# Filler matmuls placed in the TensorEngine stream to keep its clock up during pipeline fill and drain

A Trainium2 kernel in raw Bass, reviewed for correctness before it was run.

## The reference

~~~python
import numpy as np
import jax
import jax.numpy as jnp
def _softmax(x, axis=-1):
    return jax.nn.softmax(x, axis=axis)
def _gelu(x):
    return jax.nn.gelu(x, approximate=True)
def _silu(x):
    return jax.nn.silu(x)
def _sigmoid(x):
    return jax.nn.sigmoid(x)
def _layernorm(x, axis=-1, eps=1e-05):
    m = jnp.mean(x, axis=axis, keepdims=True)
    v = jnp.var(x, axis=axis, keepdims=True)
    return (x - m) / jnp.sqrt(v + eps)
def _scatter_add(tgt, idx, src, axis=0):
    return tgt.at[idx].add(src)
def _segment_sum(src, seg, n):
    return jax.ops.segment_sum(src, seg, n)
kernel_name = 'mk_audio_tower_d1_tok_audfeat256_r4_dcadad'
def setup_inputs(seed: int=0):
    np.random.seed(seed)
    _w = jnp.asarray
    def _rec_inputs():
        import jax
        import jax.numpy as jnp
        _rk = jax.random.key(seed)
        x = 7.22013e-05 + 1.00017 * jax.random.normal(jax.random.fold_in(_rk, 1), (32, 256, 128), jnp.float32)
        return x
    x = _rec_inputs()
    def _L0_tok_setup():
        import jax, jax.numpy as jnp
        import numpy as np
        FILTER_SIZE = 8
        INPUT_DIM = 128
        KERNEL_SIZE = 64
        key = jax.random.key(seed)
        k1, k2, k3, k4 = jax.random.split(key, 4)
        user_batch = jax.random.normal(k1, (32, 512, INPUT_DIM), dtype=jnp.float32)
        filt = jax.random.uniform(k2, (FILTER_SIZE, INPUT_DIM), dtype=jnp.float32)
        W_k = jax.random.uniform(k3, (FILTER_SIZE * INPUT_DIM, KERNEL_SIZE), dtype=jnp.float32)
        b_k = jax.random.uniform(k4, (KERNEL_SIZE,), dtype=jnp.float32)
        return {'user_batch': user_batch, 'filt': filt, 'W_k': W_k, 'b_k': b_k}
    _L0_tok_all = _L0_tok_setup()
    _L0_tok_in = {k: v for k, v in _L0_tok_all.items() if k in ('filt', 'W_k', 'b_k')}
    del _L0_tok_all
    def _L0_attn_setup():
        import jax, jax.numpy as jnp
        import numpy as np
        import math
        B, S, D = (4, 1024, 64)
        key = jax.random.key(seed)
        ks = jax.random.split(key, 9)
        s = 1.0 / math.sqrt(D)
        return {'src': jax.random.normal(ks[0], (B, S, D), dtype=jnp.float32), 'Wq': jax.random.normal(ks[1], (D, D), dtype=jnp.float32) * s, 'bq': jax.random.normal(ks[2], (D,), dtype=jnp.float32) * s, 'Wk': jax.random.normal(ks[3], (D, D), dtype=jnp.float32) * s, 'bk': jax.random.normal(ks[4], (D,), dtype=jnp.float32) * s, 'Wv': jax.random.normal(ks[5], (D, D), dtype=jnp.float32) * s, 'bv': jax.random.normal(ks[6], (D,), dtype=jnp.float32) * s, 'Wo': jax.random.normal(ks[7], (D, D), dtype=jnp.float32) * s, 'bo': jax.random.normal(ks[8], (D,), dtype=jnp.float32) * s}
    _L0_attn_all = _L0_attn_setup()
    _L0_attn_in = {k: v for k, v in _L0_attn_all.items() if k in ('Wq', 'bq', 'Wk', 'bk', 'Wv', 'bv', 'Wo', 'bo')}
    del _L0_attn_all
    def _L0_ffn_setup():
        import jax, jax.numpy as jnp
        import numpy as np
        D_MODEL = 64
        EXPERT_DIM = 128
        NUM_EXPERTS = 8
        TOP_K = 2
        SEQ_LEN = 512
        BATCH = 2
        key = jax.random.key(seed)
        ks = jax.random.split(key, 8)
        s = 0.02
        x = jax.random.normal(ks[0], (SEQ_LEN, BATCH, D_MODEL), dtype=jnp.float32)
        Wg = jax.random.normal(ks[1], (D_MODEL, NUM_EXPERTS), dtype=jnp.float32) * s
        bg = jax.random.normal(ks[2], (NUM_EXPERTS,), dtype=jnp.float32) * s
        bias = jnp.zeros((NUM_EXPERTS,), dtype=jnp.float32)
        W1 = jax.random.normal(ks[3], (NUM_EXPERTS, D_MODEL, EXPERT_DIM), dtype=jnp.float32) * s
        b1 = jax.random.normal(ks[4], (NUM_EXPERTS, EXPERT_DIM), dtype=jnp.float32) * s
        W2 = jax.random.normal(ks[5], (NUM_EXPERTS, EXPERT_DIM, D_MODEL), dtype=jnp.float32) * s
        b2 = jax.random.normal(ks[6], (NUM_EXPERTS, D_MODEL), dtype=jnp.float32) * s
        return {'x': x, 'Wg': Wg, 'bg': bg, 'bias': bias, 'W1': W1, 'b1': b1, 'W2': W2, 'b2': b2}
    _L0_ffn_all = _L0_ffn_setup()
    _L0_ffn_in = {k: v for k, v in _L0_ffn_all.items() if k in ('Wg', 'bg', 'bias', 'W1', 'b1', 'W2', 'b2')}
    del _L0_ffn_all
    return {'x': x, 'L0_tok_filt': _L0_tok_in['filt'], 'L0_tok_W_k': _L0_tok_in['W_k'], 'L0_tok_b_k': _L0_tok_in['b_k'], 'L0_attn_Wq': _L0_attn_in['Wq'], 'L0_attn_bq': _L0_attn_in['bq'], 'L0_attn_Wk': _L0_attn_in['Wk'], 'L0_attn_bk': _L0_attn_in['bk'], 'L0_attn_Wv': _L0_attn_in['Wv'], 'L0_attn_bv': _L0_attn_in['bv'], 'L0_attn_Wo': _L0_attn_in['Wo'], 'L0_attn_bo': _L0_attn_in['bo'], 'L0_ffn_Wg': _L0_ffn_in['Wg'], 'L0_ffn_bg': _L0_ffn_in['bg'], 'L0_ffn_bias': _L0_ffn_in['bias'], 'L0_ffn_W1': _L0_ffn_in['W1'], 'L0_ffn_b1': _L0_ffn_in['b1'], 'L0_ffn_W2': _L0_ffn_in['W2'], 'L0_ffn_b2': _L0_ffn_in['b2']}
def reference(x, L0_tok_filt, L0_tok_W_k, L0_tok_b_k, L0_attn_Wq, L0_attn_bq, L0_attn_Wk, L0_attn_bk, L0_attn_Wv, L0_attn_bv, L0_attn_Wo, L0_attn_bo, L0_ffn_Wg, L0_ffn_bg, L0_ffn_bias, L0_ffn_W1, L0_ffn_b1, L0_ffn_W2, L0_ffn_b2):
    import jax
    import jax.numpy as jnp
    def _L0_tok_ref(user_batch, filt, W_k, b_k):
        import jax, jax.numpy as jnp
        import numpy as np
        FILTER_SIZE = 8
        INPUT_DIM = 128
        KERNEL_SIZE = 64
        B, L, D = user_batch.shape
        F = filt.shape[0]
        n_win = L - F
        idx = jnp.arange(n_win)[:, None] + jnp.arange(F)[None, :]
        windows = user_batch[:, idx, :]
        W = W_k.reshape(F, D, -1)
        out = jnp.einsum('blfd,fd,fdk->blk', windows, filt, W)
        return jax.nn.relu(out + b_k)
    def _L0_attn_ref(src, Wq, bq, Wk, bk, Wv, bv, Wo, bo):
        import jax, jax.numpy as jnp
        import numpy as np
        import math
        B, S, D = (4, 1024, 64)
        q = src @ Wq.T + bq
        k = src @ Wk.T + bk
        v = src @ Wv.T + bv
        row_mask = (q[:, :, 0] != 0) & (k[:, :, 0] != 0)
        mask = row_mask[:, :, None]
        scale = 1.0 / math.sqrt(D)
        scores = jnp.einsum('bid,bjd->bij', q, k) * scale
        scores = jnp.where(mask, scores, jnp.float32(-1000000000.0))
        prob = jax.nn.softmax(scores, axis=-1)
        prob = jnp.where(mask, prob, 0.0)
        out = jnp.einsum('bij,bjd->bid', prob, v)
        return out @ Wo.T + bo
    def _L0_ffn_ref(x, Wg, bg, bias, W1, b1, W2, b2):
        import jax, jax.numpy as jnp
        import numpy as np
        D_MODEL = 64
        EXPERT_DIM = 128
        NUM_EXPERTS = 8
        TOP_K = 2
        SEQ_LEN = 512
        BATCH = 2
        x_flat = x.reshape(-1, D_MODEL)
        gate_logits = x_flat @ Wg + bg + bias
        topk_vals, topk_idx = jax.lax.top_k(gate_logits, TOP_K)
        topk_w = jax.nn.softmax(topk_vals, axis=-1)
        combine = (jax.nn.one_hot(topk_idx, NUM_EXPERTS, dtype=x.dtype) * topk_w[..., None]).sum(axis=1)
        h = jax.nn.relu(jnp.einsum('td,edh->teh', x_flat, W1) + b1)
        y = jnp.einsum('teh,ehd->ted', h, W2) + b2
        out = jnp.einsum('ted,te->td', y, combine)
        return out.reshape(x.shape)
    h = _L0_tok_ref(x, L0_tok_filt, L0_tok_W_k, L0_tok_b_k)
    h = h + _L0_attn_ref(_layernorm(h, axis=-1), L0_attn_Wq, L0_attn_bq, L0_attn_Wk, L0_attn_bk, L0_attn_Wv, L0_attn_bv, L0_attn_Wo, L0_attn_bo)
    h = h + _L0_ffn_ref(_layernorm(h, axis=-1), L0_ffn_Wg, L0_ffn_bg, L0_ffn_bias, L0_ffn_W1, L0_ffn_b1, L0_ffn_W2, L0_ffn_b2)
    return h
_drawn_inputs = setup_inputs
def setup_inputs(seed=0):
    import zlib
    import numpy as np
    out = dict(_drawn_inputs(seed))
    spreads = {'L0_ffn_bias': (0.0, 0.8)}
    factors = {'L0_attn_Wq': 3.194,
     'L0_attn_bq': 8.0,
     'L0_attn_Wk': 3.243,
     'L0_attn_bk': 64.0,
     'L0_attn_Wv': 2.801,
     'L0_attn_bv': 2.908,
     'L0_attn_bo': 3.864,
     'L0_ffn_Wg': 8.0,
     'L0_ffn_bg': 22.538,
     'L0_ffn_W1': 8.0,
     'L0_ffn_b1': 24.531,
     'L0_ffn_W2': 8.0,
     'L0_ffn_b2': 31.624}
    for name, (base, spread) in spreads.items():
        noise = np.random.default_rng([zlib.crc32(name.encode()), seed]).standard_normal(out[name].shape)
        drawn = base * np.exp(spread * noise) if base else spread * noise
        out[name] = jnp.asarray(drawn.astype(out[name].dtype))
    for name, factor in factors.items():
        out[name] = (out[name] * factor).astype(out[name].dtype)
    return out
~~~

## The kernel before

This version passed the check below.

Parts that the change does not touch are left out, as marked.

~~~python
from contextlib import ExitStack
import numpy as np
import concourse.bass as bass
from concourse import mybir
F32 = mybir.dt.float32
F32R = mybir.dt.float32r
U32 = mybir.dt.uint32
ALU = mybir.AluOpType
ACT = mybir.ActivationFunctionType
AX = mybir.AxisListType
SEQS, LEN, DIN = 32, 256, 128
TAPS, D = 8, 64
WIN = LEN - TAPS
HALF = WIN // 2
PAIR = 2
GROUPS = SEQS // PAIR
TOK = PAIR * WIN
EXPERTS, HID = 8, 128
EPAIRS = EXPERTS // 2
CHUNKS = 2 * PAIR
VCOLS = PAIR * D + 4
EPS = 1e-5
EXP_LN_SET = 6
KSCALE = D ** -0.5
HTAPS = TAPS // 2
SPAN = WIN + HTAPS
C_BTOK, C_BQ, C_BK, C_BO, C_B1, C_B2, C_FILT, C_BV = 0, 1, 2, 3, 4, 12, 16, 24
NCOLS = 25
R_BG, R_BIAS, R_QK0, R_IOTA = 0, 32, 64, 68
NROWS = 100
K_ID, K_CENTER, K_MEAN, K_FOLD = 0, 128, 256, 384
NCONST = K_FOLD + D
def audio_tower(nc, xt, wtok, cols, const, wqk, wv, wot, rows, bdg, w1, w2, out, weights_dram):
    ctx = ExitStack()
    with ctx:
        def sb(name, shape, dt=F32):
            return ctx.enter_context(nc.sbuf_tensor(name, shape, dt))
        def bank(name):
            return ctx.enter_context(nc.psum_tensor(name, [128, 512], F32))
        def sem(name):
            return ctx.enter_context(nc.semaphore(name))
# ... lines 42 to 49 left out
        eps = sb("eps", [128, 1])
        warm = sb("warm", [128, 128])
        wqk_sb = sb("wqk_sb", [128, 2 * D])
        wqk_s = sb("wqk_s", [128, 2 * D])
# ... lines 54 to 113 left out
        total = sb("total", [128, TOK])
        bank_h = [bank("bank_h0"), bank("bank_h1")]
        bank_y = [bank("bank_y0"), bank("bank_y1")]
        bank_s = [bank("bank_s0"), bank("bank_s1")]
        bank_a = bank("bank_a")
        bank_b = bank("bank_b")
        par_conv = sem("par_conv")
        par_const = sem("par_const")
# ... lines 122 to 181 left out
        WARMUP = 12
        N_CONV, N_ATTN, N_MOE = 2, 5, 4
        TOPK = 10
# ... lines 185 to 193 left out
        def run(iteration):
            for t in range(-2, GROUPS + 2):
                iteration(t, t % 2, t + 2 < GROUPS, -1 <= t < GROUPS - 1, 0 <= t < GROUPS, 1 <= t <= GROUPS, t >= 2)
        def low_parts(eng, dst, src):
            eng.tensor_tensor(dst[D:128, 0:WIN], src[0:D, :], dst[0:D, 0:WIN].bitcast(F32), ALU.subtract)
            return eng.tensor_tensor(dst[0:D, WIN:TOK], src[D:128, :], dst[D:128, WIN:TOK].bitcast(F32),
                                     ALU.subtract)
        def add(eng, m, p):
# ... lines 202 to 210 left out
        def _(sp):
            sp.dma_start(wtok_sb[:, :, :], wtok).then_inc(par_conv, 16)
            sp.dma_start(cst[:, :], const).then_inc(par_const, 16)
            for dst, src in ((wqk_sb[0:D, :], wqk), (wqk_sb[D:128, :], wqk), (wv_sb[:, :], wv), (wot_sb[:, :], wot),
                             (row[:, :], rows)):
                sp.dma_start(dst, src).then_inc(par_attn, 16)
            for dst, src in ((w1_sb[0:D, :, :], w1), (w1_sb[D:128, :, :], w1), (w2_sb[:, :, :], w2),
                             (wg_sb[:, :], bdg)):
                sp.dma_start(dst, src).then_inc(par_moe, 16)
            def store_weights(m):
                hold(sp, ct_ready, m + 1)
# ... lines 222 to 225 left out
            def spread(m, half):
# ... lines 227 to 229 left out
                for s in range(2):
                    src = weights_dram.rearrange("(p s) t -> s p t", s=2)[s:s + 1, 2 * half:2 * half + 2, :]
                    sp.dma_start(cb[s * D:s * D + D, 2 * half:2 * half + 2, :],
                                 src.to_broadcast([D, 2, TOK])).then_inc(cb_in[half], 16)
            def iteration(t, odd, d_, c_, n_, m_, f_):
                d, c, m, f = t + 2, t + 1, t - 1, t - 2
                if d_:
                    after_hold(sp, xh_ready, d - 1)
                    after_hold(sp, xl_ready, d - 1)
                    if not (isinstance(t, int) and d == 0):
                        sp.dma_start(x_sb[odd][:, :, :], xt[d]).then_inc(x_in[odd], 16)
                if m_:
# ... lines 242 to 252 left out
            for i in range(2):
                sp.wait_ge(o_out[i], 16 * GROUPS // 2)
        @block.gpsimd
        def _(pool):
            pool.memset(eps[:, :], EPS).then_inc(set_pool, 1)
            def scale(n, b):
                pool.wait_ge(rm_ready, 2 * n + b + 1)
                pool.tensor_tensor(p_sb[b][0:HALF, :, :], p_sb[b][0:HALF, :, :],
                                   rmask[0:HALF, b, :].unsqueeze(2).to_broadcast([HALF, 2, WIN]),
                                   ALU.mult).then_inc(p_ready, 1)
            def iteration(t, odd, d_, c_, n_, m_, f_):
                d, n, m, f = t + 2, t, t - 1, t - 2
                if f_:
                    add(pool, f, 2)
                if n_:
                    scale(n, 0)
                    scale(n, 1)
# ... lines 270 to 277 left out
        def _(act):
# ... lines 279 to 283 left out
            def exps(n, b):
# ... lines 285 to 287 left out
                for i in range(2):
                    last = act.activation(p_sb[b][0:HALF, i, :], bank_s[b][0:HALF, i * WIN:(i + 1) * WIN], ACT.Exp,
                                          bias=nmax[0:HALF, b, i:i + 1], accum_out=psum_p[0:HALF, b, i:i + 1])
                last.then_inc(ex_ready, 1)
            def relu(m, e):
                p, s = e // 2, e % 2
                act.wait_ge(l1_done, 8 * m + e + 1)
                after(act, y_done, 4 * m + p - 1)
                act.activation(hid[2 * (p % 2) + s][:, :], bank_h[s][:, 0:TOK], ACT.Relu,
                               bias=col[:, C_B1 + e:C_B1 + e + 1]).then_inc(hid_ready[s], 1)
            def square(g, which, src):
# ... lines 299 to 301 left out
            def rsqrt(g, which, src, used):
# ... lines 303 to 306 left out
                act.activation(rstd[which][:, :], lnv[which][:, :], ACT.Exp, scale=-0.5).then_inc(rsd[which], 1)
            def high_parts(dst, src):
                act.activation(dst[0:D, 0:WIN], src[0:D, :], ACT.Copy)
                return act.activation(dst[D:128, WIN:TOK], src[D:128, :], ACT.Copy)
            def turned(n, b):
                act.wait_ge(pt_done, 2 * n + b + 1)
                after(act, pv_done, n)
                act.activation(pt_sb[b][0:HALF, :, :], bank_s[b][0:HALF, 0:TOK].rearrange("p (a b) -> p a b", a=2),
                               ACT.Copy).then_inc(pt_ready, 1)
            def later_taps(c):
# ... lines 317 to 321 left out
            def high_queries_keys(c):
                act.wait_ge(qk_done, c + 1)
                after(act, sc_done, 2 * c)
                act.activation(qs[0:D, :], bank_b[0:D, 0:TOK], ACT.Identity, bias=bqk[0:D, :])
                act.activation(kk[D:128, 0, :], bank_b[D:128, 0:TOK], ACT.Identity,
                               bias=bqk[D:128, :]).then_inc(qkh_ready, 1)
            act.wait_ge(par_conv, 16 * N_CONV)
            act.wait_ge(set_pool, 1)
            def iteration(t, odd, d_, c_, n_, m_, f_):
                d, c, n, m = t + 2, t + 1, t, t - 1
                if m_:
                    relu(m, 1)
                if n_:
                    exps(n, 1)
                if m_:
                    relu(m, 2)
                    relu(m, 3)
                if c_:
                    rsqrt(c, 0, bank_b, xn_ready)
                if d_:
                    act.wait_ge(x_in[odd], 8 * (d - odd) + 16)
                    after(act, conv_done, d)
                    act.activation(x_hi[:, :, :], x_sb[odd][:, :, :], ACT.Copy).then_inc(xh_ready, 1)
                if c_:
                    act.wait_ge(xn_ready, c + 1)
                    after(act, qk_done, c)
                    high_parts(ts, xn).then_inc(thi, 1)
                if n_:
                    turned(n, 0)
                    turned(n, 1)
                if m_:
                    relu(m, 4)
                if c_:
                    high_queries_keys(c)
                if n_:
                    square(n, 1, bank_s[0])
                if m_:
                    relu(m, 5)
                if n_:
                    rsqrt(n, 1, bank_s[0], xn2_ready)
                if d_:
                    later_taps(d)
                if n_:
                    act.wait_ge(xn2_ready, n + 1)
                    after(act, l1_done, 8 * (n - 1))
# ... lines 367 to 373 left out
                if m_:
                    relu(m, 7)
                if n_:
                    act.wait_ge(dlt_ready, n + 1)
                    act.activation(eg[0:HALF, :], dlt[0:HALF, :], ACT.Exp).then_inc(eg_ready, 1)
                    relu(n, 0)
                if d_:
                    square(d, 0, bank_b)
                if c_:
                    exps(c, 0)
            run(iteration)
        @block.vector
        def _(dve):
            dve.memset(warm[:, :], 0.0).then_inc(warm_ready, 1)
            dve.wait_ge(par_conv, 16 * N_CONV)
            dve.tensor_tensor(wconv[:, :, :, :], wtok_sb[:, :, :].rearrange("p (s f) k -> p f s k", s=2),
# ... lines 390 to 415 left out
            def value_weights():
                dve.wait_ge(set_pe, 1)
                for b in range(PAIR):
                    rows_b = slice(b * D, b * D + D)
                    dve.tensor_copy(wval[rows_b, b * D:b * D + D], bank_y[0][rows_b, 0:D])
                    last = dve.tensor_copy(bval[:, b * D:b * D + D], bank_y[0][:, D:2 * D])
                last.then_inc(set_dve, 1)
            def expert_parameters():
# ... lines 424 to 428 left out
            def relu(m, e):
                p, s = e // 2, e % 2
                dve.wait_ge(l1_done, 8 * m + e + 1)
                after(dve, y_done, 4 * m + p - 1)
                dve.tensor_scalar(hid[2 * (p % 2) + s][:, :], bank_h[s][:, 0:TOK],
                                  col[:, C_B1 + e:C_B1 + e + 1], 0.0, ALU.add, ALU.max).then_inc(hid_ready[s], 1)
            def weigh(m, p):
                dve.wait_ge(y_done, 4 * m + p + 1)
                dve.wait_ge(cb_in[p // 2], 32 * m + 32)
                after(dve, sum_ready, 3 * m + (-1, 0, 1, 1)[p])
                dve.scalar_tensor_tensor(out=acc[p % 2][:, :], in0=bank_y[p % 2][:, 0:TOK],
                                         scalar=col[:, C_B2 + p:C_B2 + p + 1], in1=cb[:, p, :], op0=ALU.add,
                                         op1=ALU.mult).then_inc(acc_ready, 1)
            def rowmax(n, b):
                dve.wait_ge(sc_done, 2 * n + b + 1)
                after(dve, ex_ready, 2 * n + b - 1)
                dve.tensor_reduce(nmax[0:HALF, b, :], bank_s[b][0:HALF, 0:TOK].rearrange("p (a b) -> p a b", a=2),
                                  AX.X, ALU.max, negate=True).then_inc(nmax_ready, 1)
            def recip(n, b):
                dve.wait_ge(ex_ready, 2 * n + b + 1)
# ... lines 449 to 454 left out
            T = slice(0, HALF)
# ... lines 456 to 461 left out
            def logits(m):
                dve.wait_ge(gate_done, m + 1)
                dve.tensor_tensor(lg[T, :, :].rearrange("p (b i) e -> p i b e", b=PAIR),
                                  bank_s[0][T, 0:CHUNKS * EXPERTS].rearrange("p (i b e) -> p i b e", i=2, b=PAIR),
                                  gbias[T, :].rearrange("p (i b e) -> p i b e", i=2, b=PAIR), ALU.add).then_inc(topk, 1)
            def largest(m):
# ... lines 468 to 494 left out
            def second_weight(m):
                seen(m, 8)
                dve.tensor_tensor(cw2[T, :, :], oh2[T, :, :], wide(gw2[T, :]), ALU.mult).then_inc(topk, 1)
            def both_weights(m):
                seen(m, 9)
                after(dve, ct_done, m)
                dve.tensor_tensor(cw[T, :, :].rearrange("p e j -> p j e"), cw1[T, :, :], cw2[T, :, :],
                                  ALU.add).then_inc(topk, 1)
            def both_taps(c):
                dve.wait_ge(late_ready, c + 1)
                after(dve, h_ready, c)
                for b in range(PAIR):
                    last = dve.tensor_tensor(hsum[b * D:b * D + D, :], bank_a[0:D, b * SPAN:b * SPAN + WIN],
                                             late[:, b, :], ALU.add)
                last.then_inc(hsum_ready, 1)
            def keep_weights(m):
                dve.wait_ge(ct_done, m + 1)
                after(dve, ct_stored, 16 * m)
                dve.tensor_copy(ct_sb[:, :], bank_a[0:CHUNKS * EXPERTS, WIN:WIN + HALF]).then_inc(ct_ready, 1)
            def normalise(c):
                dve.wait_ge(rsd[0], c + 1)
                after(dve, v_done, c)
                after(dve, tlo, c)
                dve.tensor_tensor(xn[:, :], bank_b[:, 0:WIN], rstd[0][:, :], ALU.mult).then_inc(xn_ready, 1)
            def normalise_2(n):
                dve.wait_ge(rsd[1], n + 1)
                after(dve, gate_done, n)
                after(dve, xlo, n)
                dve.tensor_tensor(xn2[:, :], bank_s[0][:, 0:WIN], rstd[1][:, :], ALU.mult).then_inc(xn2_ready, 1)
            def keep_values(c):
                dve.wait_ge(v_done, c + 1)
                after(dve, pv_done, c)
                dve.tensor_tensor(v_sb[0:HALF, :, :],
                                  bank_s[1][0:HALF, 0:2 * VCOLS].rearrange("p (a b) -> p a b", a=2),
                                  bval[0:HALF, :].unsqueeze(1).to_broadcast([HALF, 2, VCOLS]),
                                  ALU.add).then_inc(v_ready, 1)
            def low_queries(c):
                dve.wait_ge(qkh_ready, c + 1)
                dve.scalar_tensor_tensor(out=qs[D:128, :], in0=bank_b[0:D, 0:TOK], scalar=bqk[0:D, :],
                                         in1=qs[0:D, :].bitcast(F32), op0=ALU.add,
                                         op1=ALU.subtract).then_inc(qkl_ready, 1)
            def low_keys(c):
                dve.wait_ge(qkh_ready, c + 1)
                dve.scalar_tensor_tensor(out=kk[D:128, 1, :], in0=bank_b[D:128, 0:TOK], scalar=bqk[D:128, :],
                                         in1=kk[D:128, 0, :].bitcast(F32), op0=ALU.add,
                                         op1=ALU.subtract).then_inc(qkl_ready, 1)
            def masks(c):
                dve.wait_ge(v_ready, c + 1)
                dve.tensor_scalar(kmask[0:HALF, :, :], v_sb[0:HALF, :, 130:132], 0.0, None,
                                  ALU.not_equal).then_inc(kmask_ready, 1)
                dve.wait_ge(kmask_ready, c + 1)
                dve.scalar_tensor_tensor(out=mask[0:HALF, :, :], in0=v_sb[0:HALF, :, 128:130], scalar=0.0,
                                         in1=kmask[0:HALF, :, :], op0=ALU.not_equal,
                                         op1=ALU.mult).then_inc(mask_ready, 1)
            def iteration(t, odd, d_, c_, n_, m_, f_):
                d, c, n, m, f = t + 2, t + 1, t, t - 1, t - 2
                if f_:
                    weigh(f, 3)
                if m_:
                    keep_weights(m)
                if f_:
                    add(dve, f, 3)
                if n_:
                    recip(n, 1)
                if c_:
                    normalise(c)
                if f_:
                    dve.wait_ge(fin_done, f + 1)
                    dve.tensor_tensor(h2[odd][:, :], bank_a[:, 0:WIN], h2[odd][:, :], ALU.add).then_inc(out_ready, 1)
                if c_:
                    dve.wait_ge(thi, c + 1)
                    low_parts(dve, ts, xn).then_inc(tlo, 1)
                    if isinstance(t, int) and c == 0:
                        value_weights()
                if n_:
                    dve.wait_ge(pv_done, n + 1)
                    after(dve, o_out[odd], 8 * (n - odd))
                    dve.scalar_tensor_tensor(out=h2[odd][:, :], in0=bank_s[0][:, 0:WIN], scalar=col[:, C_BO:C_BO + 1],
                                             in1=h[odd][:, :], op0=ALU.add, op1=ALU.add).then_inc(h2_ready, 1)
                if c_:
                    low_queries(c)
                    low_keys(c)
                    if isinstance(t, int) and c == 0:
                        expert_parameters()
                if m_:
                    weigh(m, 0)
                    weigh(m, 1)
                if c_:
                    keep_values(c)
                if n_:
                    normalise_2(n)
                if c_:
                    masks(c)
                if d_:
                    both_taps(d)
                    if isinstance(t, int) and d == 0:
                        attention_parameters()
                if n_:
                    logits(n)
                    dve.wait_ge(xhi, n + 1)
                    low_parts(dve, xs[odd], xn2).then_inc(xlo, 1)
                    largest(n)
                    difference(n)
                    indices(n)
                if c_:
                    rowmax(c, 0)
                if n_:
                    denominator(n)
                if m_:
                    weigh(m, 2)
                if n_:
                    one_hot(n)
                if c_:
                    rowmax(c, 1)
                if n_:
                    weights(n)
                    second_weight(n)
                if c_:
                    recip(c, 0)
                if n_:
                    both_weights(n)
            run(iteration)
        @block.tensor
        def _(pe):
            def bounded(groups):
                return min(groups, GROUPS) if isinstance(groups, int) else groups
            def conv(c, steps):
                passes = [(w, x, j) for w, x in ((wconv_hi, x_hi), (wconv_lo, x_hi), (wconv_hi, x_lo))
                          for j in range(HTAPS)]
                for k in steps:
                    w, x, j = passes[k]
                    if k == 0:
                        pe.wait_ge(xh_ready, c + 1)
                        after(pe, hsum_ready, c)
                        after(pe, ct_ready, c - 2)
                        after(pe, out_ready, c - 3)
                    if isinstance(c, int) and c == 0 and k == HTAPS:
                        pe.wait_ge(set_conv, 3)
                    if k == 2 * HTAPS:
                        pe.wait_ge(xl_ready, c + 1)
                    last = pe.matmul(bank_a[:, 0:PAIR * SPAN].rearrange("p (a b) -> p a b", a=PAIR), w[:, j, :],
                                     x[:, :, j:j + SPAN], start=(k == 0), stop=(k == len(passes) - 1))
                if len(passes) - 1 in steps:
                    last.then_inc(conv_done, 1)
            def scores(n, b):
                pe.wait_ge(k_copied, 16 * n + 16)
                pe.wait_ge(qkl_ready, 2 * n + 2)
                if b == 0:
                    after(pe, topk, TOPK * (n - 1) + 1)
                else:
                    pe.wait_ge(v_ready, n + 1)
                for i in range(2):
                    for part in range(2):
                        last = pe.matmul(bank_s[b][0:HALF, i * WIN:(i + 1) * WIN],
                                         qs[:, b * WIN + i * HALF:b * WIN + (i + 1) * HALF],
                                         kk[:, part, b * WIN:(b + 1) * WIN], start=(part == 0), stop=(part == 1))
                last.then_inc(sc_done, 1)
            def turn_p(n, b):
                pe.wait_ge(p_ready, 2 * n + b + 1)
                for j in range(2):
                    for i in range(2):
                        at = j * WIN + i * HALF
                        last = pe.transpose(bank_s[b][0:HALF, at:at + HALF],
                                            p_sb[b][0:HALF, i, j * HALF:(j + 1) * HALF], ident[0:HALF, 0:HALF])
                last.then_inc(pt_done, 1)
            def turn_weights(m):
                pe.wait_ge(topk, TOPK * m + TOPK)
                pe.wait_ge(hsum_ready, bounded(m + 3))
                if isinstance(m, int) and m + 2 >= GROUPS:
                    pe.wait_ge(ct_ready, m)
                pe.transpose(bank_a[0:CHUNKS * EXPERTS, WIN:WIN + HALF], cw[0:HALF, :, :].rearrange("p e j -> p (e j)"),
                             ident[0:HALF, 0:HALF]).then_inc(ct_done, 1)
            def hidden(m, par, e):
                if e == 0:
                    pe.wait_ge(xhi, m + 1)
                    pe.wait_ge(xlo, m + 1)
                after(pe, hid_ready[e % 2], 4 * m + e // 2)
                pe.matmul(bank_h[e % 2][:, 0:TOK], w1_hi[:, e, :], xs[par][:, :], start=True, stop=False)
                pe.matmul(bank_h[e % 2][:, 0:TOK], w1_lo[:, e, :], xs[par][:, :], start=False,
                          stop=True).then_inc(l1_done, 1)
            def expert_out(m, p):
                pe.wait_ge(hid_ready[0], 4 * m + p + 1)
                pe.wait_ge(hid_ready[1], 4 * m + p + 1)
                after(pe, acc_ready, 4 * m + p - 1)
                for s in range(2):
                    last = pe.matmul(bank_y[p % 2][s * D:s * D + D, 0:TOK], w2_sb[:, 2 * p + s, :],
                                     hid[2 * (p % 2) + s][:, :], start=True, stop=True)
                last.then_inc(y_done, 1)
            def centre(g, which, dst, src):
                pe.matmul(dst[:, 0:WIN], center, src[:, :], start=True, stop=True).then_inc(cen[which], 1)
            def variance(g, which, dst):
                pe.wait_ge(sqr[which], g + 1)
                pe.matmul(dst[:, WIN:2 * WIN], meanof, sq[which][:, :], start=True, stop=True).then_inc(var[which], 1)
            def parameter_products():
                pe.wait_ge(par_attn, 16 * N_ATTN)
                pe.wait_ge(set_dve, 3)
                for b in range(PAIR):
                    pe.matmul(bank_y[0][b * D:b * D + D, 0:D], wv_sb[:, :], wot_sb[:, :], start=True, stop=True)
                pe.matmul(bank_y[0][:, D:2 * D], bv_wide[:, :], wot_sb[:, :], start=True, stop=True).then_inc(set_pe, 1)
            pe.wait_ge(warm_ready, 1)
            for _ in range(WARMUP):
                pe.matmul(bank_h[0][:, 0:128], warm[:, :], warm[:, :], start=True, stop=True)
            pe.wait_ge(set_conv, 2)
            def fold_halves(f):
                pe.wait_ge(sum_ready, 3 * f + 3)
                pe.wait_ge(hsum_ready, bounded(f + 4))
                pe.wait_ge(ct_ready, bounded(f + 2))
                if isinstance(f, int) and f + 3 >= GROUPS:
                    pe.wait_ge(out_ready, f)
                for b in range(PAIR):
                    last = pe.matmul(bank_a[b * D:b * D + D, 0:WIN], fold, total[:, b * WIN:(b + 1) * WIN],
                                     start=True, stop=True)
                last.then_inc(fin_done, 1)
            def first_centre(c, par):
                if isinstance(c, int) and c == 0:
                    pe.wait_ge(par_const, 16)
                pe.wait_ge(h_ready, c + 1)
                after(pe, qkl_ready, 2 * c)
                centre(c, 0, bank_b, h[par])
            def attend(n):
                pe.wait_ge(pt_ready, 2 * n + 2)
                for j in range(2):
                    for b in range(PAIR):
                        last = pe.matmul(bank_s[0][b * D:b * D + D, 0:WIN], v_sb[0:HALF, j, b * D:b * D + D],
                                         pt_sb[b][0:HALF, j, :], start=(j == 0), stop=(j == 1))
                last.then_inc(pv_done, 1)
            def queries_keys(c):
                pe.wait_ge(thi, c + 1)
                pe.wait_ge(tlo, c + 1)
                pe.matmul(bank_b[:, 0:TOK], wqk_hi[:, :], ts[:, :], start=True, stop=False)
                pe.matmul(bank_b[:, 0:TOK], wqk_lo[:, :], ts[:, :], start=False, stop=True).then_inc(qk_done, 1)
            def values(c):
                if isinstance(c, int) and c == 0:
                    pe.wait_ge(set_dve, 4)
                pe.wait_ge(xn_ready, c + 1)
                after(pe, pt_ready, 2 * c)
                for i in range(2):
                    last = pe.matmul(bank_s[1][0:HALF, i * VCOLS:(i + 1) * VCOLS], xn[:, i * HALF:(i + 1) * HALF],
                                     wval[:, :], start=True, stop=True)
                last.then_inc(v_done, 1)
            def iteration(t, odd, d_, c_, n_, m_, f_):
                d, c, n, m, f = t + 2, t + 1, t, t - 1, t - 2
                even = 1 - odd
                if c_:
                    first_centre(c, even)
                if n_:
                    scores(n, 1)
                if m_:
                    hidden(m, even, 1)
                if f_:
                    expert_out(f, 3)
                if c_:
                    variance(c, 0, bank_b)
                if m_:
                    hidden(m, even, 2)
                    hidden(m, even, 3)
                    turn_weights(m)
                    expert_out(m, 0)
                if n_:
                    turn_p(n, 0)
                if f_:
                    fold_halves(f)
                if m_:
                    expert_out(m, 1)
                if n_:
                    turn_p(n, 1)
                if m_:
                    hidden(m, even, 4)
                if d_:
                    conv(d, range(0, 2))
                if c_:
                    if isinstance(t, int) and c == 0:
                        parameter_products()
                    queries_keys(c)
                if n_:
                    attend(n)
                if d_:
                    conv(d, range(2, 4))
                if m_:
                    hidden(m, even, 5)
                if d_:
                    conv(d, range(4, 6))
                if n_:
                    pe.wait_ge(h2_ready, n + 1)
                    centre(n, 1, bank_s[0], h2[odd])
                if d_:
                    conv(d, range(6, 10))
                if n_:
                    variance(n, 1, bank_s[0])
                if c_:
                    values(c)
                if d_:
                    conv(d, range(10, 12))
                if m_:
                    hidden(m, even, 6)
                    hidden(m, even, 7)
                if n_:
                    pe.wait_ge(xn2_ready, n + 1)
                    if isinstance(t, int) and n == 0:
                        pe.wait_ge(par_moe, 16 * N_MOE)
                        pe.wait_ge(set_dve, 6)
                    for i in range(2):
                        last = pe.matmul(bank_s[0][0:HALF, i * 16:i * 16 + 16], xn2[:, i * HALF:(i + 1) * HALF],
                                         wg_sb[:, :], start=True, stop=True)
                    last.then_inc(gate_done, 1)
                if m_:
                    expert_out(m, 2)
                if c_:
                    scores(c, 0)
                if n_:
                    hidden(n, odd, 0)
            run(iteration)
def constants():
    half = np.arange(128) // D
    same = (half[:, None] == half[None, :]).astype(np.float32)
    eye = np.eye(128, dtype=np.float32)
    return np.concatenate([eye, eye - same / D, same / D, np.tile(np.eye(D, dtype=np.float32), (2, 1))],
                          axis=1).astype(np.float32)
NAMES = ("x", "L0_tok_filt", "L0_tok_W_k", "L0_tok_b_k", "L0_attn_Wq", "L0_attn_bq", "L0_attn_Wk", "L0_attn_bk",
         "L0_attn_Wv", "L0_attn_bv", "L0_attn_Wo", "L0_attn_bo", "L0_ffn_Wg", "L0_ffn_bg", "L0_ffn_bias",
         "L0_ffn_W1", "L0_ffn_b1", "L0_ffn_W2", "L0_ffn_b2")
def kernel(x, L0_tok_filt, L0_tok_W_k, L0_tok_b_k, L0_attn_Wq, L0_attn_bq, L0_attn_Wk, L0_attn_bk, L0_attn_Wv,
           L0_attn_bv, L0_attn_Wo, L0_attn_bo, L0_ffn_Wg, L0_ffn_bg, L0_ffn_bias, L0_ffn_W1, L0_ffn_b1, L0_ffn_W2,
           L0_ffn_b2):
    import concourse.bacc as bacc
    from concourse.bass_utils import run_bass_kernel_spmd
    a = {k: np.asarray(v) for k, v in zip(NAMES, (
        x, L0_tok_filt, L0_tok_W_k, L0_tok_b_k, L0_attn_Wq, L0_attn_bq, L0_attn_Wk, L0_attn_bk, L0_attn_Wv,
        L0_attn_bv, L0_attn_Wo, L0_attn_bo, L0_ffn_Wg, L0_ffn_bg, L0_ffn_bias, L0_ffn_W1, L0_ffn_b1, L0_ffn_W2,
        L0_ffn_b2))}
    def diagonal(w):
        out = np.zeros((2 * D, 2 * w.shape[1]), w.dtype)
        out[0:D, 0:w.shape[1]] = w
        out[D:, w.shape[1]:] = w
        return out
    def twice(v):
        return np.concatenate([v, v]).reshape(128, 1)
    cols = np.concatenate([
        twice(a["L0_tok_b_k"]), twice(a["L0_attn_bq"]), twice(a["L0_attn_bk"]), twice(a["L0_attn_bo"]),
        a["L0_ffn_b1"].T, a["L0_ffn_b2"].reshape(EPAIRS, 128).T, a["L0_tok_filt"].T, twice(a["L0_attn_bv"])], axis=1)
    qk0 = [a["L0_attn_bq"][0:1]] * 2 + [a["L0_attn_bk"][0:1]] * 2
    rows = np.concatenate([a["L0_ffn_bg"]] * CHUNKS + [a["L0_ffn_bias"]] * CHUNKS + qk0
                          + [np.arange(EXPERTS, dtype=np.float32)] * CHUNKS)
    arrays = {
        "xt": a["x"].reshape(GROUPS, PAIR, LEN, DIN).transpose(0, 3, 1, 2),
        "wtok": a["L0_tok_W_k"].reshape(TAPS, DIN, D).transpose(1, 0, 2),
        "cols": cols,
        "const": constants(),
        "wqk": np.concatenate([a["L0_attn_Wq"].T, a["L0_attn_Wk"].T], axis=1),
        "wv": a["L0_attn_Wv"],
        "wot": a["L0_attn_Wo"].T,
        "rows": np.tile(rows, (128, 1)),
        "bdg": diagonal(a["L0_ffn_Wg"]),
        "w1": a["L0_ffn_W1"].transpose(1, 0, 2),
        "w2": a["L0_ffn_W2"].transpose(1, 0, 2),
    }
    arrays = {k: np.ascontiguousarray(v) for k, v in arrays.items()}
    nc = bacc.Bacc("TRN2", target_bir_lowering=False, num_devices=1)
    aps = [nc.dram_tensor(k, v.shape, F32, kind="ExternalInput").ap() for k, v in arrays.items()]
    out = nc.dram_tensor("out", [GROUPS, 128, WIN], F32, kind="ExternalOutput").ap()
    weights_dram = nc.dram_tensor("weights", [EXPERTS, TOK], F32).ap()
    audio_tower(nc, *aps, out, weights_dram)
    r = run_bass_kernel_spmd(nc, [arrays], core_ids=[0])
    return r.results[0]["out"].reshape(SEQS, D, WIN).transpose(0, 2, 1)
~~~

## The change

TensorE runs at half clock after a window of little activity, and the software pipeline leaves it waiting in its first and last trips. The change turns the warm-up loop into `keep_busy(dst, count)`, which multiplies the zero tile `warm` into a PSUM bank that is idle at that moment. Small batches of these matmuls go in front of waits: into `bank_y[1]` while the pipeline fills, and into `bank_s[1]` and `bank_b` while it drains. The results are never read, so the arithmetic of the kernel is meant to stay the same.

~~~diff
--- before.py
+++ after.py
@@ -691,10 +691,12 @@
                 for b in range(PAIR):
                     pe.matmul(bank_y[0][b * D:b * D + D, 0:D], wv_sb[:, :], wot_sb[:, :], start=True, stop=True)
                 pe.matmul(bank_y[0][:, D:2 * D], bv_wide[:, :], wot_sb[:, :], start=True, stop=True).then_inc(set_pe, 1)
             pe.wait_ge(warm_ready, 1)
-            for _ in range(WARMUP):
-                pe.matmul(bank_h[0][:, 0:128], warm[:, :], warm[:, :], start=True, stop=True)
+            def keep_busy(dst, count):
+                for _ in range(count):
+                    pe.matmul(dst[:, 0:128], warm[:, :], warm[:, :], start=True, stop=True)
+            keep_busy(bank_h[0], WARMUP)
             pe.wait_ge(set_conv, 2)
             def fold_halves(f):
                 pe.wait_ge(sum_ready, 3 * f + 3)
                 pe.wait_ge(hsum_ready, bounded(f + 4))
@@ -734,29 +736,41 @@
                 last.then_inc(v_done, 1)
             def iteration(t, odd, d_, c_, n_, m_, f_):
                 d, c, n, m, f = t + 2, t + 1, t, t - 1, t - 2
                 even = 1 - odd
+                if c == 0:
+                    keep_busy(bank_y[1], 9)
                 if c_:
                     first_centre(c, even)
                 if n_:
                     scores(n, 1)
                 if m_:
                     hidden(m, even, 1)
                 if f_:
                     expert_out(f, 3)
+                if c == 0:
+                    keep_busy(bank_y[1], 2)
                 if c_:
                     variance(c, 0, bank_b)
+                if c == 0:
+                    keep_busy(bank_y[1], 6)
                 if m_:
                     hidden(m, even, 2)
                     hidden(m, even, 3)
                     turn_weights(m)
                     expert_out(m, 0)
+                if n == 0:
+                    keep_busy(bank_y[1], 7)
                 if n_:
                     turn_p(n, 0)
+                if f == GROUPS - 1:
+                    keep_busy(bank_b, 6)
                 if f_:
                     fold_halves(f)
                 if m_:
                     expert_out(m, 1)
+                if n == 0:
+                    keep_busy(bank_y[1], 2)
                 if n_:
                     turn_p(n, 1)
                 if m_:
                     hidden(m, even, 4)
@@ -764,8 +778,10 @@
                     conv(d, range(0, 2))
                 if c_:
                     if isinstance(t, int) and c == 0:
                         parameter_products()
+                    if c == 1:
+                        keep_busy(bank_y[1], 2)
                     queries_keys(c)
                 if n_:
                     attend(n)
                 if d_:
@@ -787,8 +803,10 @@
                     conv(d, range(10, 12))
                 if m_:
                     hidden(m, even, 6)
                     hidden(m, even, 7)
+                if n >= GROUPS - 2 and n_:
+                    keep_busy(bank_s[1], 5)
                 if n_:
                     pe.wait_ge(xn2_ready, n + 1)
                     if isinstance(t, int) and n == 0:
                         pe.wait_ge(par_moe, 16 * N_MOE)
@@ -796,10 +814,14 @@
                     for i in range(2):
                         last = pe.matmul(bank_s[0][0:HALF, i * 16:i * 16 + 16], xn2[:, i * HALF:(i + 1) * HALF],
                                          wg_sb[:, :], start=True, stop=True)
                     last.then_inc(gate_done, 1)
+                if m == GROUPS - 1:
+                    keep_busy(bank_b, 14)
                 if m_:
                     expert_out(m, 2)
+                if c == 0:
+                    keep_busy(bank_y[1], 9)
                 if c_:
                     scores(c, 0)
                 if n_:
                     hidden(n, odd, 0)
~~~

## The check

The check is the build for the chip, then a run in the instruction-level simulator with its race detector on. The run must end, and the outputs must be finite and agree with the reference within bounds. The ways it can end:

A. it passes
B. a data race: two accesses to the same memory (SBUF, PSUM or DRAM) that nothing orders, a PSUM bank conflict among them
C. a semaphore race: a wait that different increments can meet, or an increment or clear that is not ordered with a wait and can change what the wait sees
D. deadlock or hang: instructions wait on each other for ever, whether the build finds the cycle, the simulator stops, or the run times out
E. NaN or inf turns up in an output or on the way
F. wrong values: finite, but they differ from the reference by more than the check allows
G. a read of memory that was never written or still holds another tile's data, or an access out of bounds
H. the build refuses the kernel: no space, an operand or instruction that the hardware rules do not allow, or a check of the builder such as low-precision accumulation
I. the chip stops the program with an error

## The review, before the run

`keep_busy` adds no semaphore and no wait. Each batch is therefore safe only if waits PE has already passed cover every reader of the bank, and if no later reader still wants its contents. Each batch writes zeros to all 128 partitions, columns 0..127. Constants: GROUPS=16, WIN=248, HALF=124, VCOLS=132, t from -2 to 17.

**`bank_s[1]`, `if n >= GROUPS - 2 and n_` (t=14 and t=15).** This place deserves the least trust.

At t=14, `c_` is `-1 <= t < GROUPS - 1`, which is 14 < 15 and true, so c=15 is still live. PE order in that trip is:
- `values(15)` writes `bank_s[1][0:124, 0:264]` and raises `v_done` to 16.
- No conv follows, because d=16 makes `d_` false.
- `hidden(13, 6)` and `hidden(13, 7)` run.
- Five filler matmuls write `bank_s[1][:, 0:128]`.
- Only then comes `pe.wait_ge(xn2_ready, n + 1)`.

The reader is DVE `keep_values(15)`. It waits for `v_done` 16 and reads the same 264 columns. Its completion is `v_ready`=16, and PE first waits for that in `scores(15, 1)` at t=15.

The only PE waits between `values(15)` and the filler are `hid_ready[0]` and `hid_ready[1]`, both at 4·13+3=55. ACT's `relu(13, 4)` and `relu(13, 5)` meet them. Those relus need `l1_done`, `y_done` at least 53 and earlier ACT work; none of that follows `keep_values(15)`. DVE runs `weigh(13, 0)`, `weigh(13, 1)`, `keep_values(15)`, `normalise_2(14)`. The `xn2_ready` wait would therefore have ordered the read, but it stands after the filler.

So a PE write and a DVE read of the same bank, partitions and columns are unordered. The Trainium skill's PSUM page says TensorE writing a bank and quadrant while VectorE reads it is a collision that the hardware does not arbitrate. If the filler wins outright, the first token half of group 15 has zeros in its 128 value columns, leaving only `bval`. Happening to run in the right order would not create the missing edge.

At t=15, `c_` is false. `scores(15, 1)` has waited for `v_ready` 16 and `attend(15)` for `pt_ready` 32, so every reader is covered.

**`bank_y[1]`, t=-1 and t=0.** Its first real writer is `expert_out(0, 1)` at t=1, on the same engine. Its first reader, `weigh(0, 1)`, waits for `y_done` 2. `parameter_products` and `value_weights` use `bank_y[0]`. Safe.

**`bank_b`, m=15 (t=16) and f=15 (t=17).** The last tenant is c=15. PE passed `qkl_ready` 32 in `scores(15, 0)` at t=14. That covers `low_queries` and `low_keys`, and through `qkh_ready` the ACT reads. Earlier `rsqrt` and `normalise` reads are covered by the `thi` and `tlo` waits in `queries_keys(15)`. Safe.

**Accumulation state.** `start=True` clears written bits across the bank. No group is open in `bank_y[1]`, `bank_s[1]` or `bank_b` where the fillers stand. The conv group, split over several steps, is in `bank_a`. Safe.

**Source tile.** `warm` is zeroed by `dve.memset`, and PE waits for `warm_ready` before the first use. The operands are finite and the shape is that of the old warm-up. Safe.

**Semaphores and progress.** No increments or thresholds change, and the fillers never wait, so no new cycle or count mismatch arises. The trip variables are Python ints here, so `c == 0` and the other tests resolve at build time.

**Build.** The operands are the existing 128×128 fp32 matmul in other banks, with no new allocation.

Chances: A 5%, B 87%, C 1%, D 1%, E 1%, F 4%, G 0.5%, H 0.3%, I 0.2%.

Forecast: B.

## The result

The version failed with a data race.

~~~text
PsumBankConflict: PSUM bank conflict (core 0): DVE READ(bank_s1) and the earlier PE WRITE(bank_s1) both use PSUM bank 5, partitions 0-31, and nothing orders them: the earlier instruction is PE instruction #1075 and engine DVE is only synchronized with PE instructions through #1066. Two engines may not access one 2048-byte PSUM bank within the same 32-partition quadrant at the same time, reads included and whether or not their bytes overlap (here partitions 0-127 on PE and 0-123 on DVE): the bank is one single-ported RAM per partition and the hardware does not arbitrate. On trn2 the NEFF runs to completion and NRT reports TRAINIUM_NC_ERROR_TYPE_PSUM_COLLISION (NRT_EXEC_COMPLETED_WITH_ERR, code 1004), a colliding read can return corrupted data and a colliding Activation or DVE write is mostly dropped; measured for every pairing of a PE write, an Activation read or write and a DVE read or write in one block, clean across quadrants and across banks. Order the two with a semaphore wait, or put them on different banks. (neuron-cc's scheduler fences such pairs, in a pass concourse does not run; Tile serializes the accesses to each PSUM bank.)
Prior Instruction I-5418 :  PE Matmult out=[dt.float32@bank_s1_set:[[512, 128], [1, 128]]] in=[dt.float32@warm_set:[[128, 128], [1, 128]], dt.float32@warm_set:[[128, 128], [1, 128]]] start_tensor_calc=True stop_tensor_calc=True tile_size=(128, 128) tile_position=(0, 0) 
Current Instruction I-3445 : DVE TensorTensor wait:S[pv_done]>=15 out=[dt.float32@v_sb_set:[[264, 124], [1, 264]]] in=[dt.float32@bank_s1_set:[[512, 124], [1, 264]], dt.float32@bval_set:[[132, 124], [0, 2], [1, 132]]] op=AluOpType.add  update:S[v_ready]++1
~~~

## The repair

A later version passed the same check. Against the failing version:

~~~diff
--- before.py
+++ after.py
@@ -798,20 +798,21 @@
                 if n_:
                     variance(n, 1, bank_s[0])
                 if c_:
                     values(c)
                 if d_:
                     conv(d, range(10, 12))
                 if m_:
                     hidden(m, even, 6)
                     hidden(m, even, 7)
-                if n >= GROUPS - 2 and n_:
-                    keep_busy(bank_s[1], 5)
+                if n_ and n >= GROUPS - 2:
+                    pe.wait_ge(qkl_ready, 2 * GROUPS)
+                    keep_busy(bank_b, 5)
                 if n_:
                     pe.wait_ge(xn2_ready, n + 1)
                     if isinstance(t, int) and n == 0:
                         pe.wait_ge(par_moe, 16 * N_MOE)
                         pe.wait_ge(set_dve, 6)
                     for i in range(2):
                         last = pe.matmul(bank_s[0][0:HALF, i * 16:i * 16 + 16], xn2[:, i * HALF:(i + 1) * HALF],
                                          wg_sb[:, :], start=True, stop=True)
                     last.then_inc(gate_done, 1)
~~~

## Why

**Fault.** These lines issue a PE write with no edge behind the last read of the bank:

`if n >= GROUPS - 2 and n_:`
`    keep_busy(bank_s[1], 5)`

The condition holds at t=14 and t=15. At t=14, `c_` is still true (14 < GROUPS - 1 = 15), so group c=15 is in its attention stage. PE order in that trip is:

- `values(15)` writes `bank_s[1][0:HALF, 0:264]` and raises `v_done` to 16.
- `hidden(13, 6)` and `hidden(13, 7)` follow; conv does not, since d=16.
- Five filler matmuls write `bank_s[1]`, columns 0..127, all partitions.
- `pe.wait_ge(xn2_ready, n + 1)` comes next.

DVE meanwhile runs `keep_values(15)`, which waits for `v_done` 16 and reads those 264 columns. It reports through `v_ready`. PE first waits for `v_ready` 16 in `scores(15, 1)` at t=15. Between `values(15)` and the fillers PE waits only on `hid_ready` at 55, which does not depend on `keep_values(15)`.

The message matches. The reader is a `TensorTensor` from `bank_s1` into `v_sb`, waiting for `S[pv_done]>=15`, which is `after(dve, pv_done, c)` with c=15. The writer is a `Matmult` of `warm` by `warm` into `bank_s1`. DVE knows PE through #1066 and the write is #1075, nine later. Two `hidden` calls of two matmuls plus five fillers make nine. So #1066 fits the last matmul of `values(15)` and #1075 the fifth filler, provided waits take no number of their own.

In this simulated run the filler came before the read. The fillers are zero products that overwrite, so their 128 value columns for the first token half would have been lost as well. The run stopped at the conflict, so no output shows this.

**Repair.** Two lines matter, and both are needed.

- `keep_busy(bank_b, 5)` takes the fillers out of `bank_s[1]`. The read in `keep_values(15)` is then ordered against its real writer by `v_done`.
- `pe.wait_ge(qkl_ready, 2 * GROUPS)` makes `bank_b` free. `low_queries` and `low_keys` each add 1 to `qkl_ready` per group, so 32 means both have finished for group 15. Each waits for `qkh_ready`, so ACT's reads in `high_queries_keys(15)` are finished too. `normalise(15)` is behind the `thi` and `tlo` waits of `queries_keys(15)`.

Without that wait, the first PE wait for `qkl_ready` 32 would be in `scores(15, 0)`, after the fillers, and the same kind of race would be open on `bank_b`. A version with the new bank and no wait was not run. No group 16 uses `bank_b`, so nothing wanted is overwritten.

This is a cure and not a silencing: the clobbering write is gone and a true edge stands before its replacement. DVE issues `low_keys(15)` before `keep_values(15)`, so the new wait asks for nothing that comes later than the racing read.

Swapping the condition to `n_ and n >= GROUPS - 2` changes nothing. The fillers into `bank_y[1]`, and those into `bank_b` at m=15 and f=15, are outside the repair's diff and passed with it.

**Not settled.** The evidence does not show how far the outputs would have been wrong, why the message names that one of the five fillers, or whether any filler gains time.

## On a chip

It would do harm wherever the two accesses meet: the Trainium skill's PSUM page says a TensorE write and a VectorE read of one bank and quadrant at once raise `PSUM_COLLISION`, with status 1004 and mostly wrong data for the reader. By the code, even without an overlap, a filler that lands before `keep_values(15)` replaces the first token half's value columns with zeros. No chip run is shown, so whether the timing there brings either about is open.

## The review in hindsight

The review was right in letter, place, trip and pair of instructions. The deciding step was to notice that c=15 is still live at t=14, and then to list PE's waits between `values(15)` and the fillers: only `hid_ready` at 55, with `xn2_ready` "after the filler". The tool named the same pair, a PE `Matmult` of `warm` against the DVE add into `v_sb`.

Its clearance of `bank_y[1]`, and of `bank_b` in the last two trips, agrees with the repaired version, which keeps those batches and passed.

The statement that nothing behind the `hid_ready` waits follows `keep_values(15)` leans partly on ACT helpers whose bodies are left out above, such as `square`. The run bears it out. No real flaw is seen.

## What to carry to other kernels

Before writing a throwaway result into an "idle" PSUM bank, find the bank's last reader on every other engine and the wait on the writing engine that proves this read finished. A wait placed just after the new write does not order that write behind the read. In a software pipeline, evaluate the stage predicates in the first and last trips: a stage that runs ahead can still own the bank when the current one seems to be draining. When the filler moves to another bank, check that bank's readers afresh and add the wait it needs.
